# Final weighing, gating and residual-add stage: tiles 12 to 27 processed two at a time, with new PSUM placement and semaphore counts

A Trainium2 kernel in raw Bass, reviewed for correctness before it was run.

## The reference

~~~python
import numpy as np
import jax
import jax.numpy as jnp
def _softmax(x, axis=-1):
    return jax.nn.softmax(x, axis=axis)
def _gelu(x):
    return jax.nn.gelu(x, approximate=True)
def _silu(x):
    return jax.nn.silu(x)
def _sigmoid(x):
    return jax.nn.sigmoid(x)
def _layernorm(x, axis=-1, eps=1e-05):
    m = jnp.mean(x, axis=axis, keepdims=True)
    v = jnp.var(x, axis=axis, keepdims=True)
    return (x - m) / jnp.sqrt(v + eps)
def _scatter_add(tgt, idx, src, axis=0):
    return tgt.at[idx].add(src)
def _segment_sum(src, seg, n):
    return jax.ops.segment_sum(src, seg, n)
kernel_name = 'mk_adaln_d1_jaxref_r4_93bb07'
def setup_inputs(seed: int=0):
    np.random.seed(seed)
    _w = jnp.asarray
    def _L0_attn_setup():
        import jax, jax.numpy as jnp
        import numpy as np
        B, T = (4, 1024)
        D_MODEL, N_HEADS = (256, 16)
        N_SINKS, WINDOW = (4, 128)
        D_HEAD = D_MODEL // N_HEADS
        key = jax.random.key(seed)
        k1, k2, k3, k4, k5 = jax.random.split(key, 5)
        s = D_MODEL ** (-0.5)
        x = jax.random.normal(k1, (B, T, D_MODEL), dtype=jnp.float32)
        Wq = jax.random.normal(k2, (D_MODEL, D_MODEL), dtype=jnp.float32) * s
        Wk = jax.random.normal(k3, (D_MODEL, D_MODEL), dtype=jnp.float32) * s
        Wv = jax.random.normal(k4, (D_MODEL, D_MODEL), dtype=jnp.float32) * s
        Wo = jax.random.normal(k5, (D_MODEL, D_MODEL), dtype=jnp.float32) * s
        return {'x': x, 'Wq': Wq, 'Wk': Wk, 'Wv': Wv, 'Wo': Wo}
    _L0_attn_in = _L0_attn_setup()
    def _L0_ffn_setup():
        import jax, jax.numpy as jnp
        import numpy as np
        H = 256
        M = 128
        E = 16
        TOP_K = 2
        SCALE = 2.5
        NORM_TOPK = True
        B, S = (1, 256)
        def _moe(x, gate_w, w_gate, w_up, w_down, ws_gate, ws_up, ws_down):
            T = x.shape[0]
            shared = jax.nn.silu(x @ ws_gate) * (x @ ws_up) @ ws_down
            scores = jax.nn.sigmoid(x.astype(jnp.float32) @ gate_w.T.astype(jnp.float32))
            topk_w, topk_idx = jax.lax.top_k(scores, TOP_K)
            if NORM_TOPK and TOP_K > 1:
                topk_w = topk_w / (topk_w.sum(-1, keepdims=True) + 1e-20)
            topk_w = topk_w * SCALE
            route = jnp.zeros((T, E), topk_w.dtype).at[jnp.arange(T)[:, None], topk_idx].set(topk_w)
            g = jnp.einsum('th,ehm->etm', x, w_gate)
            u = jnp.einsum('th,ehm->etm', x, w_up)
            eo = jnp.einsum('etm,emh->eth', jax.nn.silu(g) * u, w_down)
            routed = jnp.einsum('te,eth->th', route.astype(x.dtype), eo)
            return routed + shared
        key = jax.random.key(seed)
        ks = jax.random.split(key, 8)
        std = 0.02
        return {'hidden_states': jax.random.normal(ks[0], (B, S, H), jnp.float32), 'gate_w': jax.random.normal(ks[1], (E, H), jnp.float32) * std, 'w_gate': jax.random.normal(ks[2], (E, H, M), jnp.float32) * std, 'w_up': jax.random.normal(ks[3], (E, H, M), jnp.float32) * std, 'w_down': jax.random.normal(ks[4], (E, M, H), jnp.float32) * std, 'ws_gate': jax.random.normal(ks[5], (H, M), jnp.float32) * std, 'ws_up': jax.random.normal(ks[6], (H, M), jnp.float32) * std, 'ws_down': jax.random.normal(ks[7], (M, H), jnp.float32) * std}
    _L0_ffn_in = _L0_ffn_setup()
    _L0_c = _w((lambda *s: np.random.randn(*s).astype(np.float32) * 0.05)(4, 256))
    _L0_wmod = _w((lambda *s: np.random.randn(*s).astype(np.float32) * 0.05)(256, 6 * 256) * 256 ** (-0.5))
    _d = {'L0_attn_x': _L0_attn_in['x'], 'L0_attn_Wq': _L0_attn_in['Wq'], 'L0_attn_Wk': _L0_attn_in['Wk'], 'L0_attn_Wv': _L0_attn_in['Wv'], 'L0_attn_Wo': _L0_attn_in['Wo'], 'L0_ffn_gate_w': _L0_ffn_in['gate_w'], 'L0_ffn_w_gate': _L0_ffn_in['w_gate'], 'L0_ffn_w_up': _L0_ffn_in['w_up'], 'L0_ffn_w_down': _L0_ffn_in['w_down'], 'L0_ffn_ws_gate': _L0_ffn_in['ws_gate'], 'L0_ffn_ws_up': _L0_ffn_in['ws_up'], 'L0_ffn_ws_down': _L0_ffn_in['ws_down'], 'L0_c': _L0_c, 'L0_wmod': _L0_wmod}
    _x0 = _d['L0_attn_x']
    _d['L0_attn_x'] = jax.random.normal(jax.random.fold_in(jax.random.key(seed), 1), (4, 1024, 256), dtype=_x0.dtype)
    del _x0
    return _d
def reference(L0_attn_x, L0_attn_Wq, L0_attn_Wk, L0_attn_Wv, L0_attn_Wo, L0_ffn_gate_w, L0_ffn_w_gate, L0_ffn_w_up, L0_ffn_w_down, L0_ffn_ws_gate, L0_ffn_ws_up, L0_ffn_ws_down, L0_c, L0_wmod):
    def _L0_attn_ref(x, Wq, Wk, Wv, Wo):
        import jax, jax.numpy as jnp
        import numpy as np
        B, T = (4, 1024)
        D_MODEL, N_HEADS = (256, 16)
        N_SINKS, WINDOW = (4, 128)
        D_HEAD = D_MODEL // N_HEADS
        b, t, d = x.shape
        def split_heads(h):
            return h.reshape(b, t, N_HEADS, D_HEAD).transpose(0, 2, 1, 3)
        q = split_heads(x @ Wq)
        k = split_heads(x @ Wk)
        v = split_heads(x @ Wv)
        sink_k, sink_v = (k[:, :, :N_SINKS], v[:, :, :N_SINKS])
        win_k = k[:, :, N_SINKS:][:, :, -WINDOW:]
        win_v = v[:, :, N_SINKS:][:, :, -WINDOW:]
        ctx_k = jnp.concatenate([sink_k, win_k], axis=2)
        ctx_v = jnp.concatenate([sink_v, win_v], axis=2)
        t_ctx = ctx_k.shape[2]
        scale = D_HEAD ** (-0.5)
        logits = jnp.einsum('bhqd,bhkd->bhqk', q, ctx_k) * scale
        rows = jnp.arange(t)[:, None]
        cols = jnp.arange(t_ctx)[None, :]
        mask = cols <= rows + (t_ctx - t)
        logits = jnp.where(mask, logits, -jnp.inf)
        w = jax.nn.softmax(logits, axis=-1)
        w = jnp.where(jnp.isnan(w), jnp.zeros_like(w), w)
        out = jnp.einsum('bhqk,bhkd->bhqd', w, ctx_v)
        out = out.transpose(0, 2, 1, 3).reshape(b, t, d)
        return out @ Wo
    def _L0_ffn_ref(hidden_states, gate_w, w_gate, w_up, w_down, ws_gate, ws_up, ws_down):
        import jax, jax.numpy as jnp
        import numpy as np
        H = 256
        M = 128
        E = 16
        TOP_K = 2
        SCALE = 2.5
        NORM_TOPK = True
        B, S = (1, 256)
        def _moe(x, gate_w, w_gate, w_up, w_down, ws_gate, ws_up, ws_down):
            T = x.shape[0]
            shared = jax.nn.silu(x @ ws_gate) * (x @ ws_up) @ ws_down
            scores = jax.nn.sigmoid(x.astype(jnp.float32) @ gate_w.T.astype(jnp.float32))
            topk_w, topk_idx = jax.lax.top_k(scores, TOP_K)
            if NORM_TOPK and TOP_K > 1:
                topk_w = topk_w / (topk_w.sum(-1, keepdims=True) + 1e-20)
            topk_w = topk_w * SCALE
            route = jnp.zeros((T, E), topk_w.dtype).at[jnp.arange(T)[:, None], topk_idx].set(topk_w)
            g = jnp.einsum('th,ehm->etm', x, w_gate)
            u = jnp.einsum('th,ehm->etm', x, w_up)
            eo = jnp.einsum('etm,emh->eth', jax.nn.silu(g) * u, w_down)
            routed = jnp.einsum('te,eth->th', route.astype(x.dtype), eo)
            return routed + shared
        b, s, h = hidden_states.shape
        x = hidden_states.reshape(-1, h)
        out = _moe(x, gate_w, w_gate, w_up, w_down, ws_gate, ws_up, ws_down)
        return out.reshape(b, s, h)
    x = L0_attn_x
    mod = (_silu(L0_c) @ L0_wmod).reshape(L0_c.shape[0], 6, 1, -1)
    sa, ca, ga, sb, cb, gb = (mod[:, 0], mod[:, 1], mod[:, 2], mod[:, 3], mod[:, 4], mod[:, 5])
    ga = (2 * (ga >= 0) - 1) * jnp.maximum(jnp.abs(ga), 0.25)
    gb = (2 * (gb >= 0) - 1) * jnp.maximum(jnp.abs(gb), 0.25)
    h = _layernorm(x, axis=-1) * (1 + ca) + sa
    x = x + ga * _L0_attn_ref(h, L0_attn_Wq, L0_attn_Wk, L0_attn_Wv, L0_attn_Wo)
    h = _layernorm(x, axis=-1) * (1 + cb) + sb
    x = x + gb * _L0_ffn_ref(h, L0_ffn_gate_w, L0_ffn_w_gate, L0_ffn_w_up, L0_ffn_w_down, L0_ffn_ws_gate, L0_ffn_ws_up, L0_ffn_ws_down)
    return x
_drawn_inputs = setup_inputs
def setup_inputs(seed=0):
    import zlib
    import numpy as np
    out = dict(_drawn_inputs(seed))
    spreads = {}
    factors = {'L0_attn_Wq': 3.3,
     'L0_attn_Wk': 3.25,
     'L0_ffn_gate_w': 8.0,
     'L0_ffn_w_gate': 8.0,
     'L0_ffn_w_up': 8.0,
     'L0_ffn_w_down': 8.0,
     'L0_ffn_ws_gate': 8.0,
     'L0_ffn_ws_up': 8.0,
     'L0_ffn_ws_down': 8.0}
    for name, (base, spread) in spreads.items():
        noise = np.random.default_rng([zlib.crc32(name.encode()), seed]).standard_normal(out[name].shape)
        drawn = base * np.exp(spread * noise) if base else spread * noise
        out[name] = jnp.asarray(drawn.astype(out[name].dtype))
    for name, factor in factors.items():
        out[name] = (out[name] * factor).astype(out[name].dtype)
    return out
~~~

## The kernel before

This version passed the check below.

Parts that the change does not touch are left out, as marked.

~~~python
from contextlib import ExitStack
import concourse.bass as bass
from concourse import mybir
ALU = mybir.AluOpType
ACT = mybir.ActivationFunctionType
AX = mybir.AxisListType
F32 = mybir.dt.float32
BF16 = mybir.dt.bfloat16
I32 = mybir.dt.int32
U32 = mybir.dt.uint32
ds = bass.ds
SP, PE = mybir.EngineType.SP, mybir.EngineType.PE
P = 128
MASKED = -1e30
EPS = 1e-5
SATURATED = 16.6355
UNROLL = 4
def bass_adaln_attention_moe(nc, x, wq, wk, wv, wo, gate_w, w_gate, w_up, w_down, ws_gate, ws_up,
                             ws_down, cond, w_mod, out):
    B, T, D = x.shape
    NE, _, M = w_gate.shape
    H, SINKS, WINDOW = 16, 4, 128
    DH = D // H
    SCALE = DH ** -0.5
    TOPK, ROUTE_SCALE = 2, 2.5
    C = D // P
    CH = H // C
    HG = H // 4
    TPB = T // P
    TILES = B * TPB
    GROUP = 4
    GPB = TPB // GROUP
    CAP = B * T // P + 1
    MAX_TILES = (B * T * TOPK - NE) // P + NE
    MAX_TILES += -MAX_TILES % UNROLL
    MIN_TILES = B * T * TOPK // P
    SURE = MIN_TILES + UNROLL
    SPARE = SURE + 2 * UNROLL - MIN_TILES
    TABLE = MAX_TILES + UNROLL
    ROWS = (NE * CAP + SPARE) * P
    NB = B * SINKS
    DA = DH + 1
    DX = D + 2
    NPAD = NE + SPARE
    HALVES = B * GPB
    SEG = HALVES * NE
    PER_HALF = GROUP * P * TOPK // P
    PART = GROUP // 2
    PARTS = HALVES + 1
    EARLY = 3 * UNROLL
    FULL_BY = 3
    EARLY_AT = HALVES - GPB
    TABLE_AT = 4
    assert ((FULL_BY + 1) * GROUP * P * TOPK - NE * (P - 1)) / P > EARLY - 1
    ROUND = 2.0 ** 23
    NR = NE + 2 * M
    assert WINDOW == P and D == 2 * P and M == P and H * SINKS == 64
    with ExitStack() as ctx:
        def sb(name, shape, dt=F32):
            return ctx.enter_context(nc.sbuf_tensor(name, shape, dt))
        def sem(name):
            return ctx.enter_context(nc.semaphore(name))
        slots = nc.dram_tensor("slots", (ROWS, DX), F32, kind="Internal").ap()
        ys = nc.dram_tensor("ys", (TOPK * B * T + NPAD * P, D), F32, kind="Internal").ap()
        mod_rows_out = nc.dram_tensor("mod_rows_out", (B, 4 * D), F32, kind="Internal").ap()
        bank = [ctx.enter_context(nc.psum_tensor(f"bank{i}", [P, 512], F32)) for i in range(8)]
# ... lines 67 to 104 left out
        GA, SB_, CB, GB = range(4)
        def normed(b, n):
            last = TPB - 2 if b == 0 else TPB - 1
            return (slice(0, 2), slice(2, last), slice(TPB - 1, TPB), slice(last, TPB - 1))[n]
        def norm_of(b, j):
            return 0 if j < 2 else 2 if j == TPB - 1 else 3 if b == 0 and j == TPB - 2 else 1
        norms = ["a0", "00", "10", "a1", "30", "01", "20", "11"]
        for b in range(1, B):
            norms += [f"a{b + 1}", f"0{b + 1}", f"2{b}", f"1{b + 1}"] if b + 1 < B else [f"2{b}"]
        def scale_no(b, j):
            return b * (TPB - 1) + j
        def norm_no(b, n):
            return norms.index(f"{n}{b}") + 1
        PT_BANK = 6, 6, 4, 6, 5
        mod_bc = sb("mod_bc", [P, B * 4 * D])
        xs = sb("xs", [P, TILES * D])
        sm_stats = sb("sm_stats", [2 * NB, 6])
        sm_mv = sb("sm_mv", [2 * NB, 2])
# ... lines 123 to 140 left out
        HV = 8
# ... lines 142 to 183 left out
        slot_i = sb("slot_i", [P, TOPK, TPB], I32)
        val_all = sb("val_all", [P, TOPK, TILES])
        e_neg = sb("e_neg", [P, TOPK * TILES])
        score = sb("score", [P, TOPK, TILES])
        total = sb("total", [P, TILES])
        w_tok = sb("w_tok", [P, TOPK * TILES])
        tile_no = sb("tile_no", [P, 1])
        ones_row = sb("ones_row", [P, SEG])
# ... lines 192 to 215 left out
        def xt_tile(t):
            return first_xt[t] if t < EARLY else xt[:, t % UNROLL, :]
        def xt_loads(t):
            return max(t // UNROLL + 1, EARLY // UNROLL) * 16
        pt_flat = pt_win[:].rearrange("p h n -> p (h n)")
        y_sb = [pt_flat[:, k * D:(k + 1) * D] for k in range(UNROLL)]
# ... lines 222 to 224 left out
        PAIR = 2
        PAIRS = TILES // PAIR
        AHEAD = 2 * (HALVES - 2) - 1
        got_mem = [h_flat[:, n * 1024:(n + 1) * 1024] for n in range(2)]
        got_mem += [wmod_flat[:, n * 1024:(n + 1) * 1024] for n in range(3)] + [pt_flat[:, 1024:2048]]
        RING = len(got_mem)
        got_mem = [got_mem[p % RING] for p in range(AHEAD)]
        got_mem += [w_gu[:, n * 1024:(n + 1) * 1024] for n in range(PAIRS - AHEAD)]
        got_pair = [m.rearrange("p (t n d) -> p t n d", t=PAIR, n=TOPK) for m in got_mem]
        LAG = 2 * UNROLL
        def half_loaded(h):
            started = lambda h: (h + 1) * PER_HALF + NE
            return started(h) if h >= FULL_BY else min(started(h) + EARLY, started(FULL_BY))
        def weigh_at(t):
            d, odd = divmod(t - half_loaded(0) - LAG - 2, 2)
            return d if d >= 0 and not odd and d < TILES else None
        KEEP = half_loaded(0) + 2 * LAG + UNROLL
        def first_bank(d):
            return bank[4] if d < HEAD else bank[d % 2]
        HEAD = sum(weigh_at(t) is not None for t in range(SURE))
        names = """
# ... lines 246 to 254 left out
        rank_read slots_ready
        early_ready cnt_ps seg_ready seg_ps tb tables waited_apart e_ready part_ready both_ready gated_ready out_ready saved
        """.split()
        S = {n: sem(n) for n in names}
        COND_T, MOD_COLS, SMALL_T, MOD_GA_SB, MOD_CB_GB, SMALL_QK, SMALL_V, SMALL_GATE = range(1, 9)
        ld_x = [sem(f"ld_x{b}") for b in range(B)]
        (xt_in, ex_tr_ps, ex_ht, ex_gu_ps, ex_silu, ex_act_sb, ex_w, ex_y_ps, ex_y_sb, row_ready,
         y_out) = [
            [sem(f"{n}{k}") for k in range(UNROLL)] for n in """
            xt_in ex_tr_ps ex_ht ex_gu_ps ex_silu ex_act_sb ex_w ex_y_ps ex_y_sb row_ready
            y_out""".split()]
        four_out = [sem(f"four_out{n}") for n in range(2)]
        OWN = SURE - UNROLL - 1
        def y_out_sem(t):
            return y_out[t % UNROLL] if t >= OWN else four_out[t // UNROLL % 2]
        OWN_FOURS = SURE // UNROLL - 1
        scattered = [sem(f"scattered{j}") for j in range(0, TPB, 2)]
        got_in = [sem(f"got_in{r}") for r in range(RING)]
        got_late = sem("got_late")
        def got_sem(p):
            if p < AHEAD:
                return got_in[p % RING], 16 * PAIR * (p // RING + 1)
            if p == AHEAD:
                return got_late, 16 * PAIR
            return ld_x[p - AHEAD - 1], 32 + 16 * PAIR
        def got(d, n):
            return got_pair[d // PAIR][:, d % PAIR, n, :]
        def xcols(t):
            return xs[:, ds(t * D, D)]
        def part_no(half, lo=0):
            return half + (half == HALVES - 1 and lo > 0)
        def mbc(b, kind, n=1):
            return mod_bc[:, ds(b * (4 * D) + kind * D, n * D)]
        class Chain:
            def __init__(self, eng, s, i=0, per=0, at=0):
                self.eng, self.s, self.i, self.per, self.n = eng, s, i, per, at
            def done(self, ins, alone=False):
                ins.then_inc(self.s, 1)
                self.n += 1
                wait = wait_apart if alone else type(self.eng).wait_ge
                wait(self.eng, self.s, self.i * self.per + self.n)
        def wait_apart(eng, s, value):
            eng.wait_ge(s, value)
            if not isinstance(value, int):
                eng.sem_inc(S["waited_apart"], 1)
        LAST_ROW = SURE + UNROLL
        def row_col(t):
            return t if t < SURE - 1 else SURE + t % UNROLL
        def pad_rows(j):
            return pads[:, 2 * j:2 * j + DX]
        def pad_experts(eng, engine, first):
            rows = nc.values_load_multi_w_load_instructions(
# ... lines 307 to 310 left out
        def tile_count(eng):
            eng.wait_ge(S["tables"], 3)
            owned = eng.value_load(misc[0:1, NE:NE + 1], min_val=1, max_val=MAX_TILES // UNROLL - 1 - OWN_FOURS)
            return owned, eng.snap(owned + 1)
        def table(engine, first, n, top):
            return nc.values_load_multi_w_load_instructions(
                tab[0:1, ds(first, n)], (engine,), min_val=0, max_val=top,
                skip_runtime_bounds_check_because="the experts' numbers and tiles are clamped where the table is made")[1]
        block = ctx.enter_context(nc.Block())
        @block.sync
        def _(sp):
# ... lines 322 to 331 left out
            def load_x(b):
                tiles = TPB - 1 if b == 0 else TPB
                sp.dma_start(xs[:, b * TPB * D:(b * TPB + tiles) * D].rearrange("p (j d) -> p j d", d=D),
                             x[b, 0:tiles * P, :].rearrange("(j p) d -> p j d", p=P)).then_inc(ld_x[b], 16)
            load_x(0)
# ... lines 337 to 343 left out
            for b in range(B):
                sp.dma_start(mod_bc[:, b * 4 * D:(b + 1) * 4 * D], mod_rows_out[b:b + 1, :].to_broadcast([P, 4 * D]))\
                    .then_inc(S["mod_in" if b > 0 else "mod_first"], 16)
            load_x(2)
            load_x(3)
            sp.wait_ge(S["sm_done"], 1)
            for b in range(B):
                sp.wait_ge(ld_x[b], 16)
                j = b * TPB + TPB - 2
                sp.dma_start(xs[P - SINKS:P, j * D:(j + 1) * D],
                             sm_x1[b * SINKS:(b + 1) * SINKS, :]).then_inc(ld_x[b], 16)
            gu = w_gu[:].rearrange("p (c e m) -> p e c m", c=C, m=2 * M)
# ... lines 356 to 360 left out
            sp.wait_ge(S["h_ready"], TPB + 2 + 3 * 2 * C)
            sp.dma_start(w_dn[:].rearrange("p (e n) -> p e n", n=D),
                         w_down.rearrange("e p n -> p e n")).then_inc(S["ld_exp"], 16)
            sp.wait_ge(S["const"], N_CONST)
            for s in range(SPARE):
                r = (NE * CAP + s) * P
                sp.dma_start(slots[r:r + P, :], pad_rows(NE + s)).then_inc(S["pad_dmas"], 16)
            def load(row, k, t=SURE):
                sp.dma_start(xt_tile(t) if t < EARLY else xt[:, k, :], slots[ds(row, P), :]).then_inc(xt_in[k], 16)
            sp.wait_ge(S["early_ready"], 1)
            sp.wait_ge(S["at_pt"], B * (HG + 1))
            for s in scattered:
                sp.wait_ge(s, 2 * 16 * TOPK * (FULL_BY + 1) // GPB)
            for t in range(EARLY):
                if t % UNROLL == 0:
                    rows = table(SP, TABLE + t, UNROLL, ROWS - P)
                load(rows[t % UNROLL], t % UNROLL, t)
            sp.wait_ge(S["tables"], 1)
            pad_experts(sp, SP, 0)
            pad_experts(sp, SP, NE // 2)
            sp.wait_ge(S["tables"], 2)
            def load_rows(d):
                p, i = divmod(d, PAIR)
                if RING <= p < AHEAD:
                    sp.wait_ge(S["out_ready"], (p - RING + 1) * PAIR)
                sp.dma_start(got_pair[p][:, i], ys[d * TOPK * P:(d + 1) * TOPK * P, :]
                             .rearrange("(p n) d -> p n d", n=TOPK)).then_inc(got_sem(p)[0], 16)
            def save(t, n):
                sp.wait_ge(S["out_ready"], t + n)
                b, j = divmod(t, TPB)
                sp.dma_start(out[b, j * P:(j + n) * P, :].rearrange("(t p) d -> p t d", p=P),
                             xs[:, t * D:(t + n) * D].rearrange("p (t d) -> p t d", d=D)).then_inc(S["saved"], 16)
            def half_done(h):
                fours = half_loaded(h) // UNROLL
                tiles = range(fours * UNROLL)
                assert len(tiles) <= OWN + 1
                for n in range(2):
                    sp.wait_ge(four_out[n], 16 * sum(y_out_sem(t) is four_out[n] for t in tiles))
                if len(tiles) > OWN:
                    sp.wait_ge(y_out[OWN % UNROLL], 16)
            loaded = kept = 0
            for t in range(EARLY, SURE):
                k, n = t % UNROLL, t // UNROLL
                if k == 0:
                    rows = table(SP, TABLE + t, UNROLL, ROWS - P)
                if t == EARLY:
                    sp.wait_ge(S["pad_dmas"], 16 * (SPARE + NE))
                    for s in scattered:
                        sp.wait_ge(s, 2 * 16 * TOPK * B)
                sp.wait_ge(row_ready[k], n if t >= EARLY + UNROLL else 1)
                load(rows[k], k)
                if weigh_at(t + 1) is not None:
                    if loaded % GROUP == 0:
                        half_done(loaded // GROUP)
# ... lines 415 to 421 left out
            with sp.Fori(1, fours) as owned:
                u = sp.snap(owned + OWN_FOURS)
                rows = table(SP, u * UNROLL + TABLE, UNROLL, ROWS - P)
                for k in range(UNROLL):
                    wait_apart(sp, row_ready[k], u)
                    load(rows[k], k)
            for d in range(loaded, AHEAD * PAIR):
                if d % GROUP == 0:
                    half_done(d // GROUP)
# ... lines 431 to 434 left out
            for k in range(UNROLL):
                wait_apart(sp, y_out[k], (fours if k < UNROLL - 1 else fours + 1) * 16)
                wait_apart(sp, xt_in[k], sp.snap(fours + OWN_FOURS) * 16)
            for d in range(AHEAD * PAIR, TILES):
                load_rows(d)
            for t in range(kept, TILES - GROUP, PAIR):
                save(t, PAIR)
            for t in range(TILES - GROUP, TILES):
                save(t, 1)
            sp.wait_ge(S["saved"], 16 * (kept + (TILES - GROUP - kept) // PAIR + GROUP))
        @block.gpsimd
        def _(pool):
# ... lines 447 to 491 left out
            c.done(pool.memset(pads[:, D:], -1.0))
            c.done(pool.iota(token2[:], pattern=[[2 * P, TILES]], base=0, channel_multiplier=2,
                             allow_small_or_imprecise_dtypes=True))
            c.done(pool.iota(pads[:, D::2], pattern=[[P, NPAD]], base=TOPK * B * T - 1, channel_multiplier=1,
# ... lines 496 to 515 left out
            def scale(b, j):
                pool.wait_ge(S["x_centred"], scale_no(b, j) + 1)
                pool.tensor_tensor(scaled[:, j, :], scaled[:, j, :], mbc(b, CB), ALU.mult).then_inc(S["x_scaled"], 1)
            rsqrt(0, 0)
            pool.wait_ge(S["ld_ws"], 48)
# ... lines 521 to 523 left out
            for b in range(B):
# ... lines 525 to 531 left out
                if b > 0:
                    scatter(GROUP + 1)
                    pool.wait_ge(S["y_ps"], b * TPB)
                pool.tensor_tensor(wsd_gated[:], wsd_sb[:], mbc(b, GB), ALU.mult).then_inc(S["wsd_ready"], 1)
                if b > 0:
                    scatter(GROUP + 2)
# ... lines 538 to 542 left out
                if b == 0:
                    rsqrt(b, 3)
                scale(b, 6)
                pool.wait_ge(S["slots_ready"], b * GPB + 1)
                scatter(0)
                scatter(1)
                if b + 1 < B:
                    rsqrt(b + 1, 0)
                rsqrt(b, 2)
                if b + 1 < B:
                    if b == 0:
                        pool.wait_ge(S["mod_in"], 16 * (B - 1))
                    scale(b + 1, 0)
                    scale(b + 1, 1)
                scatter(2)
                scatter(3)
            for part in range(HALVES - 1, PARTS):
                pool.wait_ge(S["slots_ready"], part + 1)
                for i in range(PART):
                    scatter(GROUP + (part - HALVES + 1) * PART + i)
            def put(col, y, done):
                pool.indirect_dma_start(out=ys, out_offset=bass.IndirectOffsetOnAxis(ap=row_i[:, col:col + 1], axis=0),
                                        in_=y_sb[y], in_offset=None).then_inc(done, 16)
            def add_out(d):
                pool.wait_ge(S["gated_ready"], d + 1)
                pool.tensor_tensor(xcols(d), xcols(d), got(d, 0), ALU.add).then_inc(S["out_ready"], 1)
            for t in range(SURE):
                if t < SURE - 1:
                    pool.wait_ge(ex_y_sb[t % UNROLL], t // UNROLL + 1)
                    put(row_col(t), t % (2 * UNROLL), y_out_sem(t))
                d = weigh_at(t - 2)
                if d is not None:
                    add_out(d)
                if t == SURE - UNROLL:
                    last_owned, fours = tile_count(pool)
            with pool.Fori(1, fours) as owned:
                u = pool.snap(owned + OWN_FOURS)
                n = pool.snap(u + 1)
                for k in range(UNROLL):
                    m = n if k >= 1 else u
                    j = (k - 1) % UNROLL
                    wait_apart(pool, row_ready[j], m)
                    wait_apart(pool, ex_y_sb[j], m)
                    put(row_col(SURE + j), j, y_out[j])
            last = pool.snap(fours + OWN_FOURS)
            wait_apart(pool, row_ready[UNROLL - 1], last)
            wait_apart(pool, ex_y_sb[UNROLL - 1], last)
            put(LAST_ROW, 2 * UNROLL - 1, y_out[UNROLL - 1])
            for d in range(sum(weigh_at(t - 2) is not None for t in range(SURE)), TILES):
                add_out(d)
        @block.scalar
        def _(act):
            copy = lambda o, i: act.activation(o, i, ACT.Copy)
            for cols, s in ((slice(0, 2 * D), "ld_wmod"), (slice(2 * D, 6 * D), "ld_wmod_rows")):
                act.dma_start(wmod_sb[:, :, cols], w_mod[:, cols].rearrange("(c p) n -> p c n", p=P)).then_inc(S[s], 16)
            act.dma_start(sm_q, x[:, T - P - SINKS:T - P, :]).then_inc(S["ld_small"], 16)
            act.wait_ge(S["ld_cond"], 16)
            act.activation(cond_act[:], cond_in[:], ACT.Silu).then_inc(S["cond_ready"], 1)
            act.wait_ge(S["setup_ps"], COND_T)
            copy(cond_t[:].rearrange("p c b -> p (c b)"), bank[0][:, 0:C * B]).then_inc(S["cond_ready"], 1)
            act.wait_ge(S["const"], 3)
            act.activation(silu_first[:], minus_half[0:1, 0:1], ACT.Exp)
            for n, done in ((1, MOD_GA_SB), (2, MOD_CB_GB)):
                act.wait_ge(S["setup_ps"], done)
                copy(mod[:, n * 2 * D:(n + 1) * 2 * D], bank[4 + n][0:B, :]).then_inc(S["mod_rows"], 1)
            def small_probs():
                act.wait_ge(S["sm_ps"], 2)
                copy(sm_pt[:].rearrange("p b n -> p (b n)"), bank[2][0:H * SINKS, 0:B * NB]).then_inc(S["sm_ptr"], 1)
            def small_out_t():
                act.wait_ge(S["sm_ps"], 4)
                copy(sm_ot[:].rearrange("p c n -> p (c n)"), bank[3][:, 0:C * NB]).then_inc(S["sm_otr"], 1)
            def tanh(b, j):
                act.wait_ge(S["gu_ps"], b * TPB + j)
                act.activation(sg[:, (j - 1) % UNROLL, :], bank[1][:, NE:NE + M], ACT.Tanh, scale=0.5)\
# ... lines 617 to 623 left out
            def at_exp(b, g):
                act.wait_ge(S["at_sub"], b * (HG + 1) + g + 1)
                if g == HG:
                    act.activation(p_sink[:], p_sink[:], ACT.Exp).then_inc(S["at_exp"], 1)
                    return
                for i in range(4):
                    h = 4 * g + i
# ... lines 631 to 744 left out
            def weigh(d):
                act.wait_ge(*got_sem(d // PAIR))
                if d > 0:
                    act.wait_ge(S["both_ready"], d if d < HEAD else d - 1)
                act.activation(first_bank(d)[:, 0:D], got(d, 0), ACT.Copy, scale=w_tok[:, d:d + 1])\
                    .then_inc(S["part_ready"], 1)
            ex_h(0, 1)
# ... lines 752 to 755 left out
            for t in range(SURE):
# ... lines 757 to 763 left out
                d = weigh_at(t)
                if d is not None:
                    weigh(d)
                if t == SURE - UNROLL:
# ... lines 768 to 785 left out
        def _(pe):
# ... lines 787 to 962 left out
            def down(b, j, first=False, part=None):
# ... lines 964 to 972 left out
                mm(bank[3][:, 0:D], act_t[:, (j - 3) % UNROLL, :], wsd_gated[:], start=True, stop=True)\
                    .then_inc(S["y_ps"], 1)
            def rank(half, lo, hi, added):
                pe.wait_ge(S["masks"], part_no(half, lo) + 1)
                pe.wait_ge(S["y_added"], added)
                o = bank[3][:, D + lo * NE:D + hi * NE]
                mm(o, ones_b[:], counted_b[:, half, :].unsqueeze(1).to_broadcast([P, hi - lo, NE]), start=True,
# ... lines 980 to 1078 left out
            down(B, 1, part=HALVES)
            pe.wait_ge(S["lg_ready"], TILES)
            pe.wait_ge(S["act_t_sb"], TILES)
            pe.wait_ge(S["ld_exp"], 16 * (2 * C + 1))
            def ex_gu(k, n, first=False):
# ... lines 1084 to 1098 left out
            for t in range(SURE):
# ... lines 1100 to 1102 left out
                if t == 1:
                    pe.wait_ge(S["y_added"], TILES)
                ex_gu(k, n, t < 2)
                if t == 0:
# ... lines 1107 to 1134 left out
        def _(dve):
# ... lines 1136 to 1152 left out
            def at_keys(b):
                dve.wait_ge(S["at_k"], b + 1)
                v.tensor_tensor(kt_bd[:, 0, :, :], bank[5][:, 0:P].unsqueeze(1).to_broadcast([P, CH, P]),
                                own_rows[:].unsqueeze(2).to_broadcast([P, CH, P]), ALU.mult).then_inc(S["at_ks"], 1)
            def at_sink_max(b, at):
                dve.wait_ge(S["at_log"], b * (HG + 1) + 1)
# ... lines 1159 to 1198 left out
            def h_tile(b, j, first):
# ... lines 1200 to 1209 left out
                v.scalar_tensor_tensor(h_sb[:, j, 0:D], scaled[:, j, :] if j < TPB - 1 else centred[:, 0, :],
                                       rstd[:, j:j + 1], mbc(b, SB_), ALU.mult, ALU.add).then_inc(S["h_ready"], 1)
            def activation(b, j):
                k = (j - 1) % TPB
# ... lines 1214 to 1221 left out
                wait_apart(dve, S["lg_ready"], b * TPB + j)
                v.max(top_v[:, k, :], logit[:, k, :]).then_inc(S["top_ch"], 1)
                wait_apart(dve, S["top_ch"], b * (2 * TPB) + 2 * j - 1)
                v.max_index(top_i[:, k, :], top_v[:, k, :], logit[:, k, :]).then_inc(S["top_ch"], 1)
# ... lines 1226 to 1229 left out
            rt = Chain(dve, S["rt_ch"])
            def chosen(half, lo=0, hi=GROUP):
                b, g = divmod(half, GPB)
                n, part = hi - lo, part_no(half, lo)
                first = half * GROUP + lo
                r = slice(g * GROUP + lo, g * GROUP + hi)
                dve.wait_ge(S["top_ch"], 2 * (half * GROUP + hi))
                rt.done(v.tensor_copy(top_if[:, lo:hi, :], top_i[:, r, 0:TOPK]))
                rt.done(v.tensor_tensor(hot[:, :, lo:hi, :],
# ... lines 1239 to 1249 left out
                if hi == GROUP:
                    dve.wait_ge(S["masks"], part + 1)
                    rt.done(v.tensor_reduce(mask_sum[:], mask_b[:].rearrange("p t e -> p e t"), AX.X, ALU.add))
                    rt.done(v.tensor_tensor(counted_b[:, half + 1, :], counted_b[:, half, :], mask_sum[:], ALU.add))
            def ranked(half, lo=0, hi=GROUP):
                n, part = hi - lo, part_no(half, lo)
                dve.wait_ge(S["rank_ps"], part + 1)
# ... lines 1257 to 1260 left out
                v.tensor_tensor(place[:, lo:hi, :], bank[3][:, D + lo * NE:D + hi * NE].rearrange("p (t e) -> p t e", e=NE),
                                expert_row[:].unsqueeze(1).to_broadcast([P, n, NE]), ALU.add)\
                    .then_inc(S["rank_read"], 1)
            def placed(half, lo=0, hi=GROUP):
                g, n, part = half % GPB, hi - lo, part_no(half, lo)
                dve.wait_ge(S["rank_read"], part + 1)
# ... lines 1267 to 1386 left out
            def expert_table(step):
                if step == 0:
# ... lines 1389 to 1393 left out
                    tb.done(v.scalar_tensor_tensor(seg_k[:, NE:].rearrange("p (l e) -> p l e", e=NE),
                                                   seg_c.rearrange("p (l e) -> p l e", e=NE), -ROUND,
                                                   seg_k[:, 0:NE].unsqueeze(1).to_broadcast([P, HALVES, NE]), ALU.add,
                                                   ALU.max))
                elif step == 1:
                    tb.done(v.tensor_tensor(seg_n, seg_k[:, NE:], seg_k[:, 0:SEG], ALU.subtract))
                    tb.done(v.tensor_tensor_scan(seg_end, ones_row[:], seg_n, float(EARLY), ALU.mult, ALU.add))
                    v.tensor_scalar(seg_at[:, SEG:], seg_end[:, SEG - 1:], -1.0, None, ALU.mult).then_inc(S["tb"], 1)
                    tb.n += 1
                    tb.done(v.tensor_tensor(seg_at[:, 0:SEG], seg_k[:, NE:], seg_end, ALU.subtract))
                elif step == 2:
                    v.scalar_tensor_tensor(seg_sel[:, 0, :], seg_end, tile_no[:], seg_step[:], ALU.is_le, ALU.mult)\
                        .then_inc(S["tb"], 1)
# ... lines 1407 to 1409 left out
                    tb.done(v.tensor_reduce(seg_sum[:], seg_sel, AX.X, ALU.add))
                elif step == 3:
                    v.tensor_copy(seg_val[:, 0:1], seg_sum[:, 0:1]).then_inc(S["tb"], 1)
                    tb.n += 1
                    tb.done(v.scalar_tensor_tensor(seg_val[:, 1:2], seg_sum[:, 1:2], tile_no[:], seg_at[:, 0:1], ALU.add,
                                                   ALU.add))
                    v.tensor_tensor(seg_diag[:], ident[:].unsqueeze(1).to_broadcast([P, 2, P]),
                                    seg_val[:].unsqueeze(2).to_broadcast([P, 2, P]), ALU.mult).then_inc(S["seg_ready"], 1)
                elif step == 4:
                    dve.wait_ge(S["seg_ps"], 1)
                    tb.done(v.tensor_copy(tile_e[:, EARLY:], bank[4][:, EARLY:TABLE]))
                    v.tensor_scalar(tab[:, EARLY:TABLE], bank[4][0:1, EARLY:TABLE], NE - 1.0, 2.0 * M, ALU.min, ALU.mult)\
                        .then_inc(S["tb"], 1)
                    tb.n += 1
                    tb.done(v.scalar_tensor_tensor(seg_n[0:1, EARLY:TABLE], tile_e[0:1, EARLY:], float(CAP),
                                                   bank[4][0:1, P + EARLY:P + TABLE], ALU.mult, ALU.add))
                    v.tensor_scalar(tab[:, TABLE + EARLY:2 * TABLE], seg_n[0:1, EARLY:TABLE], float(P), None, ALU.mult)\
                        .then_inc(S["tables"], 1)
                elif step == 5:
                    tb.done(v.tensor_scalar(n_fours[:, 0:1], seg_end[0:1, SEG - 1:], 1.0 / UNROLL, -2.5 / UNROLL - OWN_FOURS, ALU.mult,
                                            ALU.add))
                    tb.done(v.tensor_scalar(n_fours[:, 1:2], n_fours[:, 0:1], ROUND, None, ALU.add))
                    v.tensor_scalar(misc[:, NE:NE + 1], n_fours[:, 1:2], -ROUND, 1.0, ALU.add, ALU.max)\
                        .then_inc(S["tables"], 1)
            DVEE = mybir.EngineType.DVE
            def ex_weights(k, e):
                return v.tensor_copy(w_now[:, k, :, :],
                                     w_gu[:].rearrange("p (c n) -> p c n", c=C)[:, :, ds(e, 2 * M)])
            for b in range(B):
# ... lines 1439 to 1441 left out
                h_tile(b, 0, first)
                if not first:
                    add_y(b - 1, 7)
                    activation(b, 0)
                if not first:
                    at_keys(b)
                    chosen(b * GPB - 1)
                h_tile(b, 1, first)
                if not first:
                    add_y(b, 0)
                if first:
# ... lines 1453 to 1455 left out
                at_less_max(b, 0, at)
                if not first:
                    dve.wait_ge(S["y_ps"], b * TPB - 1)
                    ranked(b * GPB - 1)
# ... lines 1460 to 1468 left out
                h_tile(b, 3, first)
                if not first:
                    add_y(b, 2)
                at_less_max(b, 3, at)
# ... lines 1473 to 1528 left out
            ranked(HALVES - 1, PART, GROUP)
            placed(HALVES - 1, PART, GROUP)
            def token_weights():
                dve.wait_ge(S["e_ready"], 1)
                sc = score[:].rearrange("p k t -> p (k t)")
                tb.done(v.tensor_scalar(e_neg[:], e_neg[:], 1.0, None, ALU.add))
                tb.done(v.reciprocal(sc, e_neg[:]))
                tb.done(v.tensor_tensor(total[:], score[:, 0, :], score[:, 1, :], ALU.add))
                tb.done(v.tensor_scalar(total[:], total[:], 1e-20, None, ALU.add))
                tb.done(v.reciprocal(total[:], total[:]))
                for n in range(TOPK):
                    tb.done(v.scalar_tensor_tensor(w_tok[:, n * TILES:(n + 1) * TILES], score[:, n, :], ROUTE_SCALE,
                                                  total[:], ALU.mult, ALU.mult))
            def ex_act(k, n):
                dve.wait_ge(ex_silu[k], n)
                v.tensor_tensor(act_t[:, k, :], bank[2 + k % 2][:, P:2 * P], sg[:, k, :], ALU.mult)\
                    .then_inc(ex_act_sb[k], 1)
            def rows(t, col, k, n):
                dve.wait_ge(ex_tr_ps[k], n)
                x = xt_tile(t) if isinstance(t, int) else xt[:, k, :]
                v.scalar_tensor_tensor(row_i[:, col:col + 1], x[:, D + 1:DX], tile_e[:, ds(t, 1)], x[:, D:D + 1],
                                       ALU.not_equal, ALU.add).then_inc(row_ready[k], 1)
            def both(d):
                dve.wait_ge(S["part_ready"], d + 1)
                v.scalar_tensor_tensor(bank[5][:, d % 2 * D:(d % 2 + 1) * D], got(d, 1), w_tok[:, d + TILES:d + TILES + 1],
                                       first_bank(d)[:, 0:D], ALU.mult, ALU.add).then_inc(S["both_ready"], 1)
            def gated(d):
                dve.wait_ge(S["both_ready"], d + 1)
                v.tensor_tensor(got(d, 0), bank[5][:, d % 2 * D:(d % 2 + 1) * D], mbc(d // TPB, GB), ALU.mult)\
                    .then_inc(S["gated_ready"], 1)
            def loop_rows(u, k, n):
                wait_apart(dve, y_out[k % UNROLL], owned * 16)
                rows(u * UNROLL + k, row_col(SURE + k % UNROLL), k % UNROLL, n if k >= 0 else u)
            expert_table(0)
            add_y(B, 1)
            expert_table(1)
            add_y(B, 2)
            ex_weights(2, e[2])
            for t in range(SURE):
                k, n = t % UNROLL, t // UNROLL + 1
                if t < SURE - 1:
                    rows(t, row_col(t), k, n)
                ex_act(k, n)
                if t == EARLY - 3:
                    dve.wait_ge(S["tables"], 2)
                if k == 1:
                    e = table(DVEE, t + 3, UNROLL, (NE - 1) * 2 * M)
                ex_weights((k + 3) % UNROLL, e[(k + 3) % UNROLL])
                if weigh_at(t) is not None:
                    both(weigh_at(t))
                if weigh_at(t - 1) is not None:
                    gated(weigh_at(t - 1))
                if t < 2:
                    expert_table(2 + t)
                if t == TABLE_AT or t == TABLE_AT + 1:
                    expert_table(4 + t - TABLE_AT)
                if t == EARLY + 2:
                    token_weights()
                if t == SURE - UNROLL:
                    last_owned, fours = tile_count(dve)
            with dve.Fori(1, fours) as owned:
                u = dve.snap(owned + OWN_FOURS)
                e = table(DVEE, u * UNROLL + 3, UNROLL, (NE - 1) * 2 * M)
                n = dve.snap(u + 1)
                for k in range(UNROLL):
                    loop_rows(u, k - 1, n)
                    ex_act(k, n)
                    ex_weights((k + 3) % UNROLL, e[k])
            rows(last_owned * UNROLL + (OWN_FOURS * UNROLL + UNROLL - 1), LAST_ROW, UNROLL - 1,
                 dve.snap(fours + OWN_FOURS))
            for d in range(HEAD, TILES):
                both(d)
                gated(d)
N_CONST = 33
RT_CH = 9
RT_PAIR = 7
AFTER_COUNTED = 2
_INS = ["L0_attn_x", "L0_attn_Wq", "L0_attn_Wk", "L0_attn_Wv", "L0_attn_Wo", "L0_ffn_gate_w", "L0_ffn_w_gate",
        "L0_ffn_w_up", "L0_ffn_w_down", "L0_ffn_ws_gate", "L0_ffn_ws_up", "L0_ffn_ws_down", "L0_c", "L0_wmod"]
_OUTS = [((4, 1024, 256), "float32")]
def kernel(**inputs):
    import numpy as _np
    import concourse.bacc as _bacc
    from concourse import mybir as _mybir
    from concourse.bass_utils import run_bass_kernel_spmd as _run
    nc = _bacc.Bacc("TRN2", target_bir_lowering=False, num_devices=1)
    arrays, args = {}, []
    for name in _INS:
        a = _np.ascontiguousarray(inputs[name])
        arrays[f"in_{name}_dram"] = a
        args.append(nc.dram_tensor(f"in_{name}_dram", a.shape, _mybir.dt.from_np(a.dtype), kind="ExternalInput").ap())
    for i, (shape, dtype) in enumerate(_OUTS):
        dt = _mybir.dt.from_np(_np.dtype(dtype))
        args.append(nc.dram_tensor(f"out_{i}_dram", shape, dt, kind="ExternalOutput").ap())
    bass_adaln_attention_moe(nc, *args)
    r = _run(nc, [arrays], core_ids=[0])
    got = tuple(r.results[0][f"out_{i}_dram"] for i in range(len(_OUTS)))
    return got[0]
~~~

## The change

Each of the 32 token tiles is finished by a weighted sum of its two expert rows, a multiplication by the gate and an addition into the residual. The change keeps the per-tile weighted sum but gates and adds tiles 12 to 27 in pairs, so that one VectorE and one GpSimd instruction cover 512 columns and the fixed cost per instruction is paid half as often. A pair's two sums fill a whole PSUM bank, alternating between banks 4 and 5. The helper `added(d)` converts a tile number into the new number of `gated_ready` and `out_ready` increments.

~~~diff
--- before.py
+++ after.py
@@ -278,8 +278,18 @@
                 return got_late, 16 * PAIR
             return ld_x[p - AHEAD - 1], 32 + 16 * PAIR
         def got(d, n):
             return got_pair[d // PAIR][:, d % PAIR, n, :]
+        def in_pair(d):
+            return (HEAD + 1) // PAIR * PAIR <= d < TILES - GROUP
+        def added(d):
+            lo, hi = (HEAD + 1) // PAIR * PAIR, TILES - GROUP
+            if d < lo:
+                return d + 1
+            return lo + (min(d, hi - 1) - lo) // PAIR + 1 + max(0, d - hi + 1)
+        def sums(d):
+            b = bank[4 + d // PAIR % 2] if in_pair(d) else bank[5]
+            return b[:, d % PAIR * D:(d % PAIR + 1) * D]
         def xcols(t):
             return xs[:, ds(t * D, D)]
         def part_no(half, lo=0):
             return half + (half == HALVES - 1 and lo > 0)
@@ -381,13 +391,13 @@
             sp.wait_ge(S["tables"], 2)
             def load_rows(d):
                 p, i = divmod(d, PAIR)
                 if RING <= p < AHEAD:
-                    sp.wait_ge(S["out_ready"], (p - RING + 1) * PAIR)
+                    sp.wait_ge(S["out_ready"], added((p - RING) * PAIR + PAIR - 1))
                 sp.dma_start(got_pair[p][:, i], ys[d * TOPK * P:(d + 1) * TOPK * P, :]
                              .rearrange("(p n) d -> p n d", n=TOPK)).then_inc(got_sem(p)[0], 16)
             def save(t, n):
-                sp.wait_ge(S["out_ready"], t + n)
+                sp.wait_ge(S["out_ready"], added(t + n - 1))
                 b, j = divmod(t, TPB)
                 sp.dma_start(out[b, j * P:(j + n) * P, :].rearrange("(t p) d -> p t d", p=P),
                              xs[:, t * D:(t + n) * D].rearrange("p (t d) -> p t d", d=D)).then_inc(S["saved"], 16)
             def half_done(h):
@@ -563,10 +573,14 @@
             def put(col, y, done):
                 pool.indirect_dma_start(out=ys, out_offset=bass.IndirectOffsetOnAxis(ap=row_i[:, col:col + 1], axis=0),
                                         in_=y_sb[y], in_offset=None).then_inc(done, 16)
             def add_out(d):
-                pool.wait_ge(S["gated_ready"], d + 1)
+                pool.wait_ge(S["gated_ready"], added(d))
                 pool.tensor_tensor(xcols(d), xcols(d), got(d, 0), ALU.add).then_inc(S["out_ready"], 1)
+            def add_pair(d):
+                pool.wait_ge(S["gated_ready"], added(d))
+                x = xs[:, d * D:(d + PAIR) * D].rearrange("p (t d) -> p t d", t=PAIR)
+                pool.tensor_tensor(x, x, got_pair[d // PAIR][:, :, 0, :], ALU.add).then_inc(S["out_ready"], 1)
             for t in range(SURE):
                 if t < SURE - 1:
                     pool.wait_ge(ex_y_sb[t % UNROLL], t // UNROLL + 1)
                     put(row_col(t), t % (2 * UNROLL), y_out_sem(t))
@@ -588,9 +602,12 @@
             wait_apart(pool, row_ready[UNROLL - 1], last)
             wait_apart(pool, ex_y_sb[UNROLL - 1], last)
             put(LAST_ROW, 2 * UNROLL - 1, y_out[UNROLL - 1])
             for d in range(sum(weigh_at(t - 2) is not None for t in range(SURE)), TILES):
-                add_out(d)
+                if not in_pair(d):
+                    add_out(d)
+                elif d % PAIR == 0:
+                    add_pair(d)
         @block.scalar
         def _(act):
             copy = lambda o, i: act.activation(o, i, ACT.Copy)
             for cols, s in ((slice(0, 2 * D), "ld_wmod"), (slice(2 * D, 6 * D), "ld_wmod_rows")):
@@ -1549,13 +1566,18 @@
                 v.scalar_tensor_tensor(row_i[:, col:col + 1], x[:, D + 1:DX], tile_e[:, ds(t, 1)], x[:, D:D + 1],
                                        ALU.not_equal, ALU.add).then_inc(row_ready[k], 1)
             def both(d):
                 dve.wait_ge(S["part_ready"], d + 1)
-                v.scalar_tensor_tensor(bank[5][:, d % 2 * D:(d % 2 + 1) * D], got(d, 1), w_tok[:, d + TILES:d + TILES + 1],
+                v.scalar_tensor_tensor(sums(d), got(d, 1), w_tok[:, d + TILES:d + TILES + 1],
                                        first_bank(d)[:, 0:D], ALU.mult, ALU.add).then_inc(S["both_ready"], 1)
             def gated(d):
                 dve.wait_ge(S["both_ready"], d + 1)
-                v.tensor_tensor(got(d, 0), bank[5][:, d % 2 * D:(d % 2 + 1) * D], mbc(d // TPB, GB), ALU.mult)\
+                v.tensor_tensor(got(d, 0), sums(d), mbc(d // TPB, GB), ALU.mult).then_inc(S["gated_ready"], 1)
+            def gated_pair(d):
+                dve.wait_ge(S["both_ready"], d + PAIR)
+                v.tensor_tensor(got_pair[d // PAIR][:, :, 0, :],
+                                bank[4 + d // PAIR % 2][:].rearrange("p (t d) -> p t d", t=PAIR),
+                                mbc(d // TPB, GB).unsqueeze(1).to_broadcast([P, PAIR, D]), ALU.mult)\
                     .then_inc(S["gated_ready"], 1)
             def loop_rows(u, k, n):
                 wait_apart(dve, y_out[k % UNROLL], owned * 16)
                 rows(u * UNROLL + k, row_col(SURE + k % UNROLL), k % UNROLL, n if k >= 0 else u)
@@ -1597,9 +1619,12 @@
             rows(last_owned * UNROLL + (OWN_FOURS * UNROLL + UNROLL - 1), LAST_ROW, UNROLL - 1,
                  dve.snap(fours + OWN_FOURS))
             for d in range(HEAD, TILES):
                 both(d)
-                gated(d)
+                if not in_pair(d):
+                    gated(d)
+                elif d % PAIR == 1:
+                    gated_pair(d - 1)
 N_CONST = 33
 RT_CH = 9
 RT_PAIR = 7
 AFTER_COUNTED = 2
~~~

## The check

The check is the build for the chip, then a run in the instruction-level simulator with its race detector on. The run must end, and the outputs must be finite and agree with the reference within bounds. The ways it can end:

A. it passes
B. a data race: two accesses to the same memory (SBUF, PSUM or DRAM) that nothing orders, a PSUM bank conflict among them
C. a semaphore race: a wait that different increments can meet, or an increment or clear that is not ordered with a wait and can change what the wait sees
D. deadlock or hang: instructions wait on each other for ever, whether the build finds the cycle, the simulator stops, or the run times out
E. NaN or inf turns up in an output or on the way
F. wrong values: finite, but they differ from the reference by more than the check allows
G. a read of memory that was never written or still holds another tile's data, or an access out of bounds
H. the build refuses the kernel: no space, an operand or instruction that the hardware rules do not allow, or a check of the builder such as low-precision accumulation
I. the chip stops the program with an error

## The review, before the run

**Constants.** TILES=32, UNROLL=4, SURE=68, `half_loaded(0)`=36. `weigh_at` is non-empty at t=46,48,…,66, so HEAD=11. `in_pair` holds for 12 ≤ d < 28. Tiles 0–11 and 28–31 stay single.

**Semaphore counts: safe.**
- `gated_ready` gets 12 single increments, 8 from pairs and 4 single, 24 in all. `added` gives 12 for d=11, 13 for 12 and 13, 20 for 26 and 27, 21 for 28 and 24 for 31.
- Pool's static loop does `add_out` 0–9, and its tail starts at 10. `out_ready` therefore follows the same sequence.
- `load_rows` waits only for p=6..10, which gives `added(1)`..`added(9)`, i.e. 2..10 as before.
- The visible `save` calls cover aligned pairs or the last four tiles. `save(12, 2)` waits for 13 and `save(31, 1)` for 24.

**Progress: safe.** For d ≥ 11, `weigh(d)` waits for `both_ready` ≥ d-1, that is `both(d-2)`, and never for a gating. DVE runs `both(12)`, `both(13)`, `gated_pair(12)`, `both(14)`, and no cycle arises. `got_sem` already required both rows of a pair to be loaded.

**Shapes and operands: safe.**
- `got_pair[..][:, :, 0, :]`, the rearranged bank and the broadcast `mbc` are all [128,2,256].
- Each DVE instruction has one PSUM tensor input, and Pool touches SBUF only.
- A pair starts on an even tile, so `d // TPB` is the same for both members.
- Both halves of a bank are written before `gated_pair` reads them; it waits for `both_ready` ≥ d+2.
- The arithmetic is unchanged.

**In-place gating: safe.** `gated_pair(d)` overwrites `got(d,0)` and `got(d+1,0)` after ACT has read both, because `both(d+1)` waited for `part_ready` ≥ d+2.

**Bank 4: safe in the visible code.** Its last other user is `weigh(10)`/`both(10)` through `first_bank`. ACT moves to banks 0 and 1 from d=11. The visible seg-table read is at t=4. Columns 256:512 are newly used at this stage; no visible PE write in the expert phase targets them.

**PSUM reuse by DVE itself: least trust.** The code does not rely on program order alone within DVE: `gated` waits on DVE's own `both_ready`. The Trainium skill's VectorE page likewise says that the drain between DVE instructions does not make a same-engine dependence safe, though it measures only read-after-write.

The old code alternated halves of bank 5. `gated(d)` read one half, `both(d+1)` wrote the other, and the wait in `gated(d+1)` put `gated(d)` behind a completion before `both(d+2)` reused its half. Pairs keep this property by alternating banks:
- `gated(11)` reads bank 5 and `both(12)` writes bank 4.
- `gated_pair(12)` reads bank 4, `both(14)` writes bank 5, and `both(16)` returns to bank 4 only after `gated_pair(14)` has waited for `both(15)`.

The exit from the paired range breaks it. For d=26, `4 + d // PAIR % 2` is 4 + 13 % 2 = 5, so `gated_pair(26)` reads all of bank 5. The next DVE instruction is `both(28)`. Tile 28 is not paired, so `sums(28)` is `bank[5][:, 0:256]`, half of what is being read.

The only wait between them is `part_ready` ≥ 29. It comes from `weigh(28)`, which needs `both_ready` ≥ 27, i.e. `both(26)`, plus a DMA load. Both can happen before `gated_pair(26)`. No one on this path waits for the `gated_ready` increment of `gated_pair(26)`. The write-after-read rests on DVE program order alone.

On an in-order engine the values would probably be right. A detector that asks for an observed completion would report a race on bank 5. Alternating pair banks would be needless if DVE order were enough, which suggests the completion matters. `both(29)` is covered, since `gated(28)` waits for `both(28)`. Putting tile 28 in bank 4, or waiting for `gated_ready` ≥ 20 before `both(28)`, would close the gap.

Chances: A 0.42, B 0.50, C 0.02, D 0.02, E 0.005, F 0.015, G 0.005, H 0.01, I 0.005.

Forecast: B.

## The result

The version failed with a data race.

~~~text
RaceCondition: Single-core race (core 0)
WRITE(bank5) without proper synchronization with prior op READ(bank5) which is DVE instruction #851, but this WRITE is only synchronized with DVE instructions through #850.
Prior Instruction I-7053 : DVE TensorTensor wait:S[both_ready]>=28 out=[dt.float32@w_gu_set+2048:[[8192, 128], [512, 2], [1, 256]]] in=[dt.float32@bank5_set:[[512, 128], [1, 512]], dt.float32@mod_bc_set+3840:[[4096, 128], [0, 2], [1, 256]]] op=AluOpType.mult  update:S[gated_ready]++1
Current Instruction I-7055 : DVE TensorScalarPtr wait:S[part_ready]>=29 out=[dt.float32@bank5_set:[[512, 128], [1, 256]]] in=[dt.float32@w_gu_set+3328:[[8192, 128], [1, 256]], dt.float32@w_tok_set+60:[[64, 128], [1, 1]], dt.float32@bank0_set:[[512, 128], [1, 256]]] op0=AluOpType.mult reverse0=False op1=AluOpType.add reverse1=False apply_transpose=False is_tensor_scalar_addr=False is_scalar_tensor_tensor=True is_tensor_tensor_scan=False negate_second_output=False  update:S[both_ready]++1
Prior Instruction Traceback:
  File
~~~

## The repair

A later version passed the same check. Against the failing version:

~~~diff
--- before.py
+++ after.py
@@ -281,19 +281,19 @@
             return got_pair[d // PAIR][:, d % PAIR, n, :]
         def in_pair(d):
             return (HEAD + 1) // PAIR * PAIR <= d < TILES - GROUP
         def added(d):
             lo, hi = (HEAD + 1) // PAIR * PAIR, TILES - GROUP
             if d < lo:
                 return d + 1
             return lo + (min(d, hi - 1) - lo) // PAIR + 1 + max(0, d - hi + 1)
         def sums(d):
-            b = bank[4 + d // PAIR % 2] if in_pair(d) else bank[5]
+            b = bank[4 + d // PAIR % 2] if d >= (HEAD + 1) // PAIR * PAIR else bank[5]
             return b[:, d % PAIR * D:(d % PAIR + 1) * D]
         def xcols(t):
             return xs[:, ds(t * D, D)]
         def part_no(half, lo=0):
             return half + (half == HALVES - 1 and lo > 0)
         def mbc(b, kind, n=1):
             return mod_bc[:, ds(b * (4 * D) + kind * D, n * D)]
         class Chain:
             def __init__(self, eng, s, i=0, per=0, at=0):
~~~

## Why

**The fault.** The fault is in where the new code puts the sums as it leaves the paired range.

`in_pair(d)` holds for 12 ≤ d < 28, since HEAD is 11, `TILES` is 32 and `GROUP` is 4. In the failing version `sums(d)` reads

`b = bank[4 + d // PAIR % 2] if in_pair(d) else bank[5]`

For the last pair, d=26, the bank is 4 + 13 % 2 = 5. Tile 28 falls through to `else bank[5]`. The last pair and the first single tile after it therefore share a bank.

**The tool's message.** The final loop issues `both(27)`, then `gated_pair(26)`, then `both(28)` on VectorE.
- The prior instruction waits for `both_ready` ≥ 28, which is `d + PAIR` for d=26. It reads all 512 columns of bank 5, and writes `w_gu` at 2048, the memory of pair 13.
- The current instruction waits for `part_ready` ≥ 29, which is d + 1 for d=28. It writes 256 columns of bank 5 from column 0. Its inputs fit tile 28 too: `w_tok` + 60 is 28 + 32, and bank 0 is `first_bank(28)`.

The wait inside `gated_pair(26)` covers `both(27)`. That agrees with "only synchronized with DVE instructions through #850", the reader being #851. The wait in `both(28)` adds nothing newer. `weigh(28)` waits for `both_ready` ≥ 27, so it proves `both(26)` complete, and nothing on this path waits for the `gated_ready` increment of `gated_pair(26)`. The read by `gated_pair(26)` is never observed as complete before the write.

**Why the earlier version had no such race.** There `both(d+2)` reused the half that `gated(d)` had read. Between them stood `gated(d+1)`, whose wait for `both(d+1)` also put `gated(d)` behind a completion. Merging two gatings into one removed that intermediate wait. Inside the paired range, alternating banks replaces it: `both(16)` reuses bank 4 only after `gated_pair(14)` has waited for `both(15)`.

**The repair.** One line changes: the condition in `sums` becomes `d >= (HEAD + 1) // PAIR * PAIR`, so the alternation runs on to the last tile.
- Tiles 28 and 29 go to bank 4, since 14 % 2 is 0. Its last reader is `gated_pair(24)`, which precedes `both(27)` on VectorE, and `gated_pair(26)` waited for `both(27)`.
- Tiles 30 and 31 go to bank 5. By then `gated(28)` has waited for `both(28)`, which follows `gated_pair(26)`.
- `gated(28)` still reads bank 4 just before `both(29)` writes it, but in the other 256 columns. The version that first passed relied on the same split of bank 5.

This cures the fault under the checker's rule: the next writer goes to another bank, and bank 5 is reused only behind an observed completion. It does not hide the access or add a dummy wait.

`added`, the waits in `load_rows`, `save` and `add_out`, the function `add_pair`, and the operands of `gated_pair` are the same in the passing version. The failure went away without a change to them. A wait in front of `both(28)` for `gated_ready` ≥ 20, the value of `added(26)`, should also order the pair; not run.

**Not settled.** The report is all that is printed of the failing run, and it does not show whether the output values would have been right.

## On a chip

Harm on a chip is possible in principle but not shown: `both(28)` would have to write columns of bank 5 before `gated_pair(26)` had read them, and both run on VectorE, whose queue the Trainium skill's "VectorE: DVE Perf Modes" and PSUM pages together describe as strict FIFO with a pipeline drain between instructions. The VectorE page also says that a next instruction that is not held starts earlier, and that the drain does not make a same-engine read-after-write safe, but it gives no measurement for a write after a read into PSUM, and nothing shown ran on a chip.

## The review in hindsight

The review was right in letter, place and cause. The deciding step was to evaluate the bank formula at the edge of the paired range instead of trusting the alternation seen inside it: "For d=26, `4 + d // PAIR % 2` is 4 + 13 % 2 = 5", set against `sums(28)` in bank 5.

It then asked what `both(28)` had actually waited for. It followed `part_ready` back to `weigh(28)` and its wait for `both_ready` ≥ 27, and found no completion newer than the reader. The tool's message names that same pair of instructions.

It also worked out why the old code was safe, namely that the wait in `gated(d+1)` put `gated(d)` behind a completion. That showed what merging two gatings had taken away.

One of its arguments is weaker than the rest: that alternating banks "would be needless if DVE order were enough" infers the checker's rule from the style of the code. The self-wait in `gated` and the chain of completions point the same way without it; that the detector asks for a completion here was shown by the run. Of its two suggested fixes, moving tile 28 to bank 4 is part of what the repair does; the wait on `gated_ready` was not run.

## What to carry to other kernels

When instructions are merged, list the waits that vanish with them: a wait for a data dependence may also have been what ordered an older read before the reuse of its buffer. Where buffers alternate over only part of a loop, evaluate the index formula at the last trip of the special range and the first trip after it, since two neighbours can land on the same buffer. For each reuse, name the semaphore wait or explicit drain that proves the previous reader complete; this check refused program order on the same engine as proof.
